# A change to a kernel

A Trainium2 kernel in raw Bass. Each change is traced through the code before it is run; then its result is given, and at the end why.

## The inputs

From the reference program:

~~~python
kernel_name = 'mk_conv_seq_d2_conv_nchw128_r2_482877'
~~~

The reference program's inputs, by name, type and shape:

~~~text
x: float32 [8, 64, 64, 64]
L0_conv_k_td: float32 [9, 64, 64]
L0_conv_k_dt: float32 [9, 64, 64]
L0_conv_k_lr: float32 [9, 64, 64]
L0_conv_k_rl: float32 [9, 64, 64]
L1_conv_gn1_w: float32 [64]
L1_conv_gn1_b: float32 [64]
L1_conv_w_qkv: float32 [384, 64]
L1_conv_w_out: float32 [64, 128]
L1_conv_gn2_w: float32 [64]
L1_conv_gn2_b: float32 [64]
~~~

## The kernel

This version passes the check below. Parts that the changes do not touch are left out, as marked.

~~~python
import numpy as np
import concourse.bass as bass
from concourse import mybir
from contextlib import ExitStack
F32 = mybir.dt.float32
F16 = mybir.dt.float16
ALU = mybir.AluOpType
ACT = mybir.ActivationFunctionType
B, C, H, W = 8, 64, 64, 64
KW = 9
P = 2 * C
J = W // 2
HALO = 2
RJ = J + 2 * HALO
TAPS = 2 * HALO + 1
ROW = B * J
STEPS = H - 1
GROUPS = 2
GB = B // GROUPS
SLOTS = 3
LOW_SCALE = 256.0
PROJ_SCALE = 2.0
BODY = 9
LONG_BODY = 21
RAW_ROWS = 7
RAW_SLOTS = 3
RAW_B = RAW_ROWS * W + 2
assert H == W and STEPS % BODY == 0 and LONG_BODY == RAW_ROWS * RAW_SLOTS and STEPS % LONG_BODY == 0
HEADS, DH = 4, 32
assert HEADS * DH == P
NW = W * J
CHUNK = 512
NCHUNK = NW // CHUNK
UNITS = 2 * NCHUNK
KBANKS = NW // 2 // P
EPS_GN, EPS_ATTN = 1e-5, 1e-6
SUBS = 4
SUB = CHUNK // SUBS
HALVES = slice(0, J // 2), slice(J // 2, J)
BLOCKS = STEPS // BODY
def constants():
    p = np.arange(P)
    head = p // DH
    group = (p % C) // 2
    row = np.arange(SUBS * DH)
    places = SUBS * head[:, None] + (row // DH)[None, :] == (row % DH)[None, :]
    return np.concatenate([np.eye(P), head[:, None] == head[None, :], (group[:, None] == group[None, :]) / 4.0,
                           places], axis=1).astype(np.float32)
def build(nc, x, k_td, k_dt, k_lr, k_rl, gn1_w, gn1_b, w_qkv, w_out, gn2_w, gn2_b, consts, out):
    with ExitStack() as ctx:
        def sb(name, shape, dt=F32):
            return ctx.enter_context(nc.sbuf_tensor(name, shape, dt))
        def sem(name):
            return ctx.enter_context(nc.semaphore(name))
        scan_rows = sb("scan_rows", [P, SLOTS * ROW + B * (W + 2)])
        state = scan_rows[:, 0:SLOTS * ROW].rearrange("p (s b j) -> p s b j", s=SLOTS, b=B)
        parts = sb("parts", [P, 4 * NW], F16)
        nw, nr = 4 * TAPS * P, SLOTS * B * RJ
        w_high, w_low = (parts[:, n * nw:(n + 1) * nw].rearrange("p (s t n) -> p s t n", s=4, t=TAPS) for n in range(2))
        high, low, high_down = (parts[:, 2 * nw + n * nr:2 * nw + (n + 1) * nr]
                                .rearrange("p (s b j) -> p s b j", s=SLOTS, b=B) for n in range(3))
# ... lines 62 to 64 left out
        bank = [ctx.enter_context(nc.psum_tensor(f"bank{n}", [P, 512], F32)) for n in range(8)]
# ... lines 66 to 68 left out
        cols = cols_w[:, :].rearrange("p (w b j) -> p w b j", w=W, b=B)
        raw = cols_w[:, 0:RAW_SLOTS * B * RAW_B].rearrange("p (s b e) -> p s b e", s=RAW_SLOTS, b=B)
        row0 = scan_rows[:, SLOTS * ROW:].rearrange("p (b w) -> p b w", b=B)
        flat_h = rows_h[:, :, :, :].rearrange("p h b j -> p (h b j)")
# ... lines 73 to 75 left out
        yn = sb("yn", [P, 2, NW])
        wts = yn[:, :, :].rearrange("p r n -> p (r n)")[:, 0:4 * TAPS * P].rearrange("p (s t n) -> p s t n", s=4, t=TAPS)
        tok = sb("tok", [P, 2, 512])
        kp = sb("kp", [P, 4, 512])
# ... lines 80 to 89 left out
        part = sb("part", [P, 1])
        half = sb("half", [P, B])
        wl = sb("wl", [P, 3, 2, C])
        wol = sb("wol", [C, P])
        w_two = sb("w_two", [P, 2, P])
        w_two_high = sb("w_two_high", [P, 2, P], F16)
        w_two_low = sb("w_two_low", [P, 2, 2, P], F16)
        two_idents = sb("two_idents", [P, C], F16)
        w_v = sb("w_v", [P, P])
        w_o = sb("w_o", [P, C])
        norm = sb("norm", [P, 4])
        stats = tok[:, :, :].rearrange("p r n -> p (r n)")[:, 0:B * (2 * BLOCKS - 1) * 6]\
            .rearrange("p (b s k) -> p b s k", b=B, s=2 * BLOCKS - 1)
        agg = sb("agg", [P, B, 2])
        dev = sb("dev", [P, B])
        spread = sb("spread", [P, B])
        scale1 = sb("scale1", [P, B])
        bias1 = sb("bias1", [P, 1])
        shift1 = sb("shift1", [P, B])
        acc_g = sb("acc_g", [P, P])
        acc_s = sb("acc_s", [P, 2 * P])
        den_w = sb("den_w", [P, SUBS * DH])
        kv = sb("kv", [P, P])
        mix = sb("mix", [P, C])
        den = sb("den", [P, SUB])
        recip = sb("recip", [P, 2, SUB])
        stats2 = sb("stats2", [P, NCHUNK, 6])
        agg2 = sb("agg2", [P, 2])
        dev2 = sb("dev2", [P, 4])
        scale2 = sb("scale2", [P, 2])
        shift2 = sb("shift2", [P, 2])
        zeroed = sem("zeroed")
        wts_loaded = [sem(f"wts_loaded{k}") for k in range(4)]
        row0_loaded = sem("row0_loaded")
        raw_loaded = [sem(f"raw_loaded{s}") for s in range(RAW_SLOTS)]
        row_ready = [sem(f"row_ready{g}") for g in range(GROUPS)]
        high_ready = [sem(f"high_ready{g}") for g in range(GROUPS)]
        low_ready = [sem(f"low_ready{g}") for g in range(GROUPS)]
        down_ready = [sem(f"down_ready{g}") for g in range(GROUPS)]
        w_high_ready = [sem(f"w_high_ready{k}") for k in range(4)]
        w_low_ready = [sem(f"w_low_ready{k}") for k in range(4)]
        conv_done = [sem(f"conv_done{g}") for g in range(GROUPS)]
        saved = sem("saved")
        stored = sem("stored")
        consts_loaded, norm_loaded, proj_loaded = sem("consts_loaded"), sem("norm_loaded"), sem("proj_loaded")
        wt_done, wt_ready = sem("wt_done"), sem("wt_ready")
        stat_ready, stat_done = sem("stat_ready"), sem("stat_done")
        chain = sem("chain")
        high_part, low_part = sem("high_part"), sem("low_part")
        first_yn, first_high, first_low = sem("first_yn"), sem("first_high"), sem("first_low")
        yn_ready, tok_done, tok_ready = sem("yn_ready"), sem("tok_done"), sem("tok_ready")
        key_done, key_exp, kp_ready, acc_used = sem("key_done"), sem("key_exp"), sem("kp_ready"), sem("acc_used")
        query_done, query_read, qp_ready = sem("query_done"), sem("query_read"), sem("qp_ready")
        acc_read, small_done, small_read = sem("acc_read"), sem("small_done"), sem("small_read")
        recip_ready, normed, norm2 = sem("recip_ready"), sem("normed"), sem("norm2")
        bounced = sem("bounced")
        passed = sem("passed")
        var_ready, scale_ready = sem("var_ready"), sem("scale_ready")
        recip_sent = [sem(f"recip_sent{m}") for m in range(2)]
        normed_last = sem("normed_last")
        proj_done, proj_read = sem("proj_done"), sem("proj_read")
        affine_ready, affine_done, fin_ready = sem("affine_ready"), sem("affine_done"), sem("fin_ready")
        def at_least(eng, s, n):
            if not isinstance(n, int) or n > 0:
                eng.wait_ge(s, n)
        def settled(eng):
            eng.sem_inc(passed, 1)
        def split_weights(eng, k):
            eng.wait_ge(wts_loaded[k], 64)
            eng.tensor_copy(w_high[:, k], wts[:, k]).then_inc(w_high_ready[k], 1)
            eng.wait_ge(w_high_ready[k], 1)
            eng.tensor_tensor(wts[:, k], wts[:, k], w_high[:, k], ALU.subtract).then_inc(w_high_ready[k], 1)
            eng.wait_ge(w_high_ready[k], 2)
            eng.tensor_scalar(w_low[:, k], wts[:, k], LOW_SCALE, None, ALU.mult).then_inc(w_low_ready[k], 1)
        def small_step(b, n):
            if isinstance(b, int):
                return n + 1 if b == 1 else 6 * b - 8 + (n - 3 if b == B + 1 else n + 1)
            return b * 6 + (n - 7)
        def chunk_of(i):
            return slice(i * CHUNK, (i + 1) * CHUNK)
        def has_next(b, cur):
            return cur and not (isinstance(b, int) and b == B - 1)
        def low_of(eng, b, par, d, ready):
            at_least(eng, high_part, 2 * b + (d + 1))
            here, there = slice(d * C, (d + 1) * C), slice((1 - d) * C, (2 - d) * C)
            eng.tensor_tensor(stacked[there, par, d], yn[here, par], stacked[here, par, d], ALU.subtract)\
               .then_inc(ready, 1)
        def batches(eng, body):
            for b in (0, 1):
                body(b, b % 2, True, b >= 1, False)
            with eng.Fori(0, (B - 4) // 2) as n:
                for i in range(2):
                    body(n * 2 + (2 + i), i, True, True, True)
            for b in (B - 2, B - 1):
                body(b, b % 2, True, True, True)
            body(B, 0, False, True, True)
            body(B + 1, 1, False, False, True)
        def spread_heads(m, u):
            src = bounce[m, u * DH:u * DH + HEADS * SUBS, :]
            return bass.AP(tensor=src.tensor, offset=src.offset, ap=[[CHUNK, HEADS], [0, DH], [1, CHUNK]])
        bounce = nc.dram_tensor("bounce", (2, P, SUB), F32).ap()
        block = ctx.enter_context(nc.Block())
        @block.sync
        def _(sp):
            def load_weights(s, k):
                for pi, po, tap, pair in ((0, 0, 0, 0), (1, 1, 0, 0), (1, 0, 1, 0), (0, 1, 1, 1)):
                    n = TAPS - tap
                    sp.dma_start(wts[pi * C:(pi + 1) * C, s, pair:pair + n, po * C:(po + 1) * C],
                                 k[tap:KW:2, :, :].rearrange("t i o -> i t o")).then_inc(wts_loaded[s], 16)
            sp.dma_start(row0[0:C, :, 1:1 + W], x[:, :, 0, :].rearrange("b c w -> c b w")).then_inc(row0_loaded, 16)
            sp.dma_start(row0[C:P, :, 0:W], x[:, :, 0, :].rearrange("b c w -> c b w")).then_inc(row0_loaded, 16)
            sp.wait_ge(zeroed, 1)
            load_weights(0, k_td)
            for n in range(STEPS // RAW_ROWS):
                s = n % RAW_SLOTS
                h0 = 1 + n * RAW_ROWS
                if n >= RAW_SLOTS:
                    for g in range(GROUPS):
                        sp.wait_ge(row_ready[g], 1 + (n - RAW_SLOTS + 1) * RAW_ROWS)
                for half in range(2):
                    sp.dma_start(raw[half * C:(half + 1) * C, s, :, 1 - half:1 - half + RAW_ROWS * W],
                                 x[:, :, h0:h0 + RAW_ROWS, :].rearrange("b c h w -> c b (h w)"))\
                      .then_inc(raw_loaded[s], 16)
                if n == 1:
                    for s_, k in ((1, k_dt), (2, k_lr), (3, k_rl)):
                        load_weights(s_, k)
            sp.dma_start(cst[:, :], consts).then_inc(consts_loaded, 16)
            for d in range(2):
                sp.dma_start(wl[:, :, d, :], w_qkv.rearrange("(t o) c -> o t c", t=3)).then_inc(proj_loaded, 16)
            sp.dma_start(wol[:, :], w_out).then_inc(proj_loaded, 16)
            for n, v in enumerate((gn1_w, gn1_b, gn2_w, gn2_b)):
                for d in range(2):
                    sp.dma_start(norm[d * C:(d + 1) * C, n:n + 1], v.rearrange("(c a) -> c a", a=1))\
                      .then_inc(norm_loaded, 16)
            def broadcast(c, m):
                at_least(sp, recip_ready, 2 * c + m + 1)
                settled(sp)
                at_least(sp, recip_sent[m], 64 * c)
                settled(sp)
                sp.dma_start(bounce[m], recip[:, m, :]).then_inc(bounced, 16)
                at_least(sp, bounced, 16 * (2 * c + m + 1))
                settled(sp)
                at_least(sp, normed, UNITS * c)
                for u in range(4):
                    sp.dma_start(recip_b[:, 4 * m + u, :], spread_heads(m, u)).then_inc(recip_sent[m], 16)
            def store(c, rows, fin=fin):
                for d in range(2):
                    dst = out[bass.ds(c, 1), :, :, :] if not isinstance(c, int) else out[c:c + 1]
                    dst = dst.rearrange("o c (j d) w -> d (o c) j w", d=2)[d]
                    sp.dma_start(dst[:, rows, :], fin[d * C:(d + 1) * C, rows, :]).then_inc(stored, 16)
            for c in range(2):
                for m in range(2):
                    broadcast(c, m)
            with sp.Fori(0, (B - 4) // 2) as n:
                for i in range(2):
                    c = n * 2 + (2 + i)
                    for m in range(2):
                        broadcast(c, m)
                    at_least(sp, fin_ready, n * 2 + (i + 2))
                    settled(sp)
                    store(n * 2 + i, slice(0, J))
            for m in range(2):
                broadcast(B - 2, m)
            sp.wait_ge(fin_ready, B - 2)
            store(B - 4, slice(0, J))
            for m in range(2):
                broadcast(B - 1, m)
            for c in (B - 3, B - 2):
                sp.wait_ge(fin_ready, c + 2)
                store(c, slice(0, J))
            for h, rows in enumerate(HALVES):
                sp.wait_ge(fin_ready, B + 1 + h)
                store(B - 1, rows, fin_last)
            sp.wait_ge(stored, 1 + 32 * (B + 1))
        @block.gpsimd
        def _(pool):
            nc.gpsimd.memset(wts[:, :, TAPS - 1, 0:C], 0.0)
            nc.gpsimd.memset(wts[:, :, 0, C:P], 0.0).then_inc(zeroed, 1)
            nc.gpsimd.memset(high[:, :, :, :], 0.0)
            nc.gpsimd.memset(high_down[:, :, :, :], 0.0)
            nc.gpsimd.memset(low[:, :, :, :], 0.0).then_inc(zeroed, 1)
            for count in (affine_ready, fin_ready, stored):
                pool.sem_inc(count, 1)
            nc.gpsimd.memset(ones[:], 1.0)
            nc.gpsimd.memset(row_of_ones[:], 1.0)
            nc.gpsimd.memset(minus_one[:], -1.0)
            nc.gpsimd.memset(part[:], 1.0 / DH)
            nc.gpsimd.memset(half[:], -0.5)
            nc.gpsimd.memset(w_two_low[:], 0.0).then_inc(zeroed, 1)
            for k in range(1, 4):
                split_weights(pool, k)
            pool.wait_ge(var_ready, 1)
            nc.gpsimd.tensor_tensor(scale1[:, :], dev[:, :], half[:, :], ALU.pow).then_inc(scale_ready, 1)
            pool.wait_ge(scale_ready, 1)
            nc.gpsimd.tensor_scalar(scale1[:, :], scale1[:, :], norm[:, 0:1], 1.0 / PROJ_SCALE, ALU.mult,
                                    ALU.mult).then_inc(scale_ready, 1)
            def normalise_units(b, par, m):
                at_least(pool, recip_sent[m], 64 * b)
                for u in range(4 * m, 4 * m + 4):
                    nc.gpsimd.tensor_tensor(qp[:, 1 - par, u, :], qp[:, 1 - par, u, :], recip_b[:, u, :],
                                            ALU.mult).then_inc(normed, 1)
            def iteration(b, par, cur, prev, pp):
                if cur and prev:
                    normalise_units(b, par, 0)
                if pp:
                    at_least(pool, small_read, small_step(b, 5))
                    nc.gpsimd.tensor_tensor(scale2[:, par:par + 1], dev2[:, 1:2], half[:, 0:1], ALU.pow)\
                        .then_inc(scale_ready, 1)
                    at_least(pool, scale_ready, 2 * b - 1)
                    settled(pool)
                    nc.gpsimd.tensor_scalar(scale2[:, par:par + 1], scale2[:, par:par + 1], norm[:, 2:3], None,
                                            ALU.mult).then_inc(scale_ready, 1)
                    at_least(pool, scale_ready, 2 * b)
                    settled(pool)
                    nc.gpsimd.tensor_scalar(shift2[:, par:par + 1], dev2[:, 3:4], scale2[:, par:par + 1],
                                            norm[:, 3:4], ALU.mult, ALU.add).then_inc(affine_ready, 1)
                if cur and prev:
                    normalise_units(b, par, 1)
                if pp and prev:
                    at_least(pool, affine_done, b - 1)
                    at_least(pool, stored, b * 32 - 63)
                    nc.gpsimd.tensor_tensor(
                        fin[:, :, :].rearrange("p j w -> p w j"),
                        proj[:, par, :].rearrange("p (w j) -> p w j", j=J),
                        cols[:, :, bass.ds(b - 2, 1), :].rearrange("p w o j -> p w (o j)"), ALU.add)\
                        .then_inc(fin_ready, 1)
            batches(pool, iteration)
        @block.tensor
        def _(pe):
            pe.wait_ge(zeroed, 2)
            for k in range(4):
                rows = (1, 64, 128, 191)[k]
                pe.wait_ge(w_low_ready[k], 1)
                with pe.Fori(0, STEPS - BODY + 1, BODY) as s:
                    for u in range(BODY):
                        for g in range(GROUPS):
                            pe.wait_ge(high_ready[g], s + (rows + u))
                            for part_n, (rows_16, ready, w) in enumerate(
                                    ((high, None, w_high), (high_down, down_ready, w_low), (low, low_ready, w_high))):
                                if ready is not None:
                                    pe.wait_ge(ready[g], s + (rows + u))
                                for d in range(TAPS):
                                    last = nc.tensor.matmul(conv[g][u % SLOTS][:, 0:GB * J], w[:, k, d, :],
                                                            rows_16[:, u % SLOTS, g * GB:(g + 1) * GB, d:d + J],
                                                            start=part_n == 0 and d == 0,
                                                            stop=part_n == 2 and d == TAPS - 1)
                            last.then_inc(conv_done[g], 1)
            pe.wait_ge(zeroed, 3)
            pe.wait_ge(consts_loaded, 16)
            pe.wait_ge(proj_loaded, 48)
            for n in range(3):
                nc.tensor.transpose(tok_ps[:, n * P:(n + 1) * P], wl[:, n].rearrange("p d c -> p (d c)"), ident)
            nc.tensor.transpose(acc_ps[:, 0:C], wol[:, :], cst[0:C, 0:C]).then_inc(wt_done, 1)
            for n, v in enumerate((agg[:, :, 0], spread[:, :])):
                pe.wait_ge(stat_ready, n + 1)
                nc.tensor.matmul(small_ps[:, n * B:(n + 1) * B], group_mean, v, start=True, stop=True)\
                    .then_inc(stat_done, 1)
            def token_major(b, par, i):
                first = isinstance(b, int) and b == 0
                if first and i == 0:
                    pe.wait_ge(wt_ready, 2)
                if first and i < NCHUNK - 1:
                    pe.wait_ge(first_low, 2 * i + 2)
                elif first or i == 0:
                    at_least(pe, low_part, 2 * (b + 1))
                at_least(pe, tok_ready, 4 * b + i)
                for n in range(4):
                    at = (4 * i + n) * P
                    for d in range(2):
                        t = nc.tensor.matmul(tok_ps[:, n * P + d * C:n * P + (d + 1) * C],
                                             stacked[:, par, d, at:at + P], two_idents[:, :], start=True, stop=True)
                t.then_inc(tok_done, 1)
            def keys(b, par, i):
                for m in (2 * i, 2 * i + 1):
                    at_least(pe, kp_ready, KBANKS * b + m - 1)
                    nc.tensor.matmul(key_ps[m % 2][:, :], row_of_ones[:, 0:P], row_of_ones[:, :], start=True, stop=False)
                    for n in range(2):
                        at = (2 * m + n) * P
                        for d in range(2):
                            for part_n, w in enumerate((w_two_high[:, 1], w_two_low[:, d, 1])):
                                k = nc.tensor.matmul(key_ps[m % 2][:, (2 * n + d) * P:(2 * n + d + 1) * P],
                                                     stacked[:, par, d, at:at + P], w,
                                                     start=False, stop=n == d == part_n == 1)
                    k.then_inc(key_done, 1)
            def queries(b, par, i):
                for d in range(2):
                    u = 2 * i + d
                    at_least(pe, query_read, UNITS * b + u - 1)
                    for part_n, w in enumerate((w_two_high[:, 0], w_two_low[:, d, 0])):
                        q = nc.tensor.matmul(query_ps[d][:, :], w, stacked[:, par, d, i * CHUNK:(i + 1) * CHUNK],
                                             start=part_n == 0, stop=part_n == 1)
                    q.then_inc(query_done, 1)
            def gather(b, i):
# ... lines 383 to 391 left out
                for n in range(4):
                    last = nc.tensor.matmul(acc_ps[DH * n:DH * (n + 1), P:3 * P], ones[:, :],
                                            kp[:, (2 * i + n // 2) % 4, (n % 2) * 2 * P:(n % 2 + 1) * 2 * P],
                                            start=False, stop=i == 3, skip_group_check=True)
                last.then_inc(acc_used, 1)
            def small(b, n, prev):
                at_least(pe, small_read, small_step(b, n) - 1)
                if n == 0 or not prev and n == 4:
                    at_least(pe, proj_read, NCHUNK * (b - 2) + 2)
                if n == 0:
                    at_least(pe, acc_read, b)
                    for d in range(2):
                        nc.tensor.matmul(small_ps[:, 0:1], acc_s[:, d * P:(d + 1) * P], part[:, :],
                                         start=d == 0, stop=d == 1)
                    last = nc.tensor.matmul(small_ps[:, P:2 * P], w_v[:, :], acc_g[:, :], start=True, stop=True)
                if n == 2:
                    last = nc.tensor.matmul(small_ps[:, 0:C], kv[:, :], w_o[:, :], start=True, stop=True)
                if n >= 4:
                    at_least(pe, stat_ready, 2 * (b - 2) + n - 1)
                    last = nc.tensor.matmul(small_ps[:, 0:1], group_mean, agg2[:, 0:1] if n == 4 else dev2[:, 2:3],
                                            start=True, stop=True)
                last.then_inc(small_done, 1)
            def denominators(b, par, m):
                at_least(pe, small_read, small_step(b, 2 * m + 1) - 1)
                at_least(pe, qp_ready, UNITS * (b - 1) + 4 * m + 4)
                for s in range(SUBS):
                    for u in range(4):
                        last = nc.tensor.matmul(small_ps[DH * u:DH * (u + 1), 0:SUB], den_w[:, s * DH:(s + 1) * DH],
                                                qp[:, 1 - par, 4 * m + u, s * SUB:(s + 1) * SUB],
                                                start=s == 0, stop=s == SUBS - 1)
                last.then_inc(small_done, 1)
            def output(c, cpar, i):
                at_least(pe, proj_read, NCHUNK * c + (0, 0, 1, 3)[i])
                if isinstance(c, int) and c == B - 1:
                    pe.wait_ge(normed_last, 2 * i + 2)
                else:
                    at_least(pe, normed, UNITS * c + 2 * i + 2)
                for d in range(2):
                    last = nc.tensor.matmul(proj_ps[i][d * C:(d + 1) * C, :], mix[:, :],
                                            qp[:, cpar, 2 * i + d, :], start=True, stop=True)
                last.then_inc(proj_done, 1)
            def iteration(b, par, cur, prev, pp):
                for i in range(4):
# ... lines 435 to 455 left out
                    if i == 3 and prev:
                        at_least(pe, small_read, small_step(b, 2))
                        output(b - 1, 1 - par, 0)
                    if cur and i == 3:
                        gather(b, 3)
                    if i == 3 and prev:
                        at_least(pe, small_read, small_step(b, 5 if pp else 3))
                        output(b - 1, 1 - par, 1)
            batches(pe, iteration)
        @block.vector
        def _(dve):
            def row_low_part(slot, g, rows):
                gb = slice(g * GB, (g + 1) * GB)
                dve.wait_ge(row_ready[g], rows)
                nc.vector.tensor_tensor(low[:, slot, gb, HALO:HALO + J], state[:, slot, gb, :],
                                        high[:, slot, gb, HALO:HALO + J], ALU.subtract).then_inc(low_ready[g], 1)
            def start(g, rows, src):
                gb = slice(g * GB, (g + 1) * GB)
                nc.vector.tensor_copy(high[:, 0, gb, HALO:HALO + J], src).then_inc(high_ready[g], 1)
                nc.vector.tensor_copy(state[:, 0, gb, :], src).then_inc(row_ready[g], 1)
                row_low_part(0, g, rows)
            def step(u, g, rows, add, beside):
                slot = (u + 1) % SLOTS
                gb = slice(g * GB, (g + 1) * GB)
                for to, ready in ((high[:, slot, gb, HALO:HALO + J], high_ready), (state[:, slot, gb, :], row_ready)):
                    nc.vector.scalar_tensor_tensor(
                        out=to, in0=conv[g][u % SLOTS][:, 0:GB * J].rearrange("p (b j) -> p b j", b=GB), scalar=0.0, in1=add,
                        op0=ALU.max, op1=ALU.add).then_inc(ready[g], 1)
                beside(g)
                row_low_part(slot, g, rows)
            dve.wait_ge(row0_loaded, 32)
            dve.wait_ge(zeroed, 2)
            for g in range(GROUPS):
                start(g, 1, row0[:, g * GB:(g + 1) * GB, 1:1 + W:2])
            split_weights(dve, 0)
            for k in range(4):
                base = k * STEPS
                save = (1, 65, 128, 191)[k]
                rows = (1, 64, 128, 191)[k]
                if k == 2:
                    dve.wait_ge(saved, 128)
                    for g in range(GROUPS):
                        start(g, rows, cols[:, 0, g * GB:(g + 1) * GB, :])
                body = LONG_BODY if k < 3 else BODY
                def steps(n, stat=None):
                    s = n * body
                    down = n * -body + (H - 2)
                    for u in range(body):
                        if k == 0 and u % RAW_ROWS == 0:
                            dve.wait_ge(raw_loaded[u // RAW_ROWS], n * 32 + 32)
                        dve.wait_ge(saved, s + max(save + u - 2, (1, 0, 0, 190)[k]))
                        for g in range(GROUPS):
                            gb = slice(g * GB, (g + 1) * GB)
                            if k == 0:
                                r = u % RAW_ROWS
                                add = raw[:, u // RAW_ROWS, gb, 1 + r * W:1 + (r + 1) * W:2]
                            elif k == 2:
                                add = cols[:, bass.ds(s + (u + 1), 1), gb, :].rearrange("p o b j -> p (o b) j")
                            else:
                                src = rows_h if k == 1 else cols
                                add = src[:, bass.ds(down - u, 1), gb, :].rearrange("p o b j -> p (o b) j")
                            dve.wait_ge(conv_done[g], s + (base + u + 1))
                            step(u, g, s + (rows + u + 1), add,
                                 lambda g: stat(u, g) if stat is not None and u < B else None)
                if k < 3:
                    with dve.Fori(0, STEPS // body) as n:
                        steps(n)
                else:
                    steps(0)
                    with dve.Fori(1, BLOCKS) as n:
                        def stat(b, g):
                            first, count = ((0, BODY // 2), (BODY // 2, BODY - BODY // 2))[g]
                            nc.vector.bn_stats(stats[:, b, bass.ds(n * 2 + (g - 2), 1), :].rearrange("p o s -> p (o s)"),
                                               cols[:, bass.ds(n * -BODY + (W + first), count), b, :])
                        steps(n, stat)
            def link(ins, count):
                ins.then_inc(chain, 1)
                dve.wait_ge(chain, count)
            dve.wait_ge(saved, 254)
            dve.wait_ge(norm_loaded, 16 * 8)
            nc.vector.tensor_scalar(bias1[:, :], norm[:, 1:2], 1.0 / PROJ_SCALE, None, ALU.mult)
            for b in range(B):
                last = nc.vector.bn_stats(stats[:, b, 2 * BLOCKS - 2, :], cols[:, 0:W - (BLOCKS - 1) * BODY, b, :])
            link(last, 1)
            for b in range(B):
                last = nc.vector.bn_aggr(agg[:, b, :], stats[:, b, :, :].rearrange("p n s -> p (n s)"))
            last.then_inc(stat_ready, 1)
            dve.wait_ge(wt_ready, 1)
            for d in range(2):
                half_p = slice(d * C, (d + 1) * C)
                last = nc.vector.tensor_tensor(w_two_low[half_p, d], w_two[half_p], w_two_high[half_p], ALU.subtract)
            last.then_inc(wt_ready, 1)
            dve.wait_ge(stat_ready, 1)
            dve.wait_ge(stat_done, 1)
# ... lines 550 to 560 left out
            def normalise(b, par):
                at_least(dve, query_done, UNITS * (b - 1))
                one = lambda v: v[:, bass.ds(b, 1)]
                nc.vector.tensor_scalar(yn[:, par, :].rearrange("p (w j) -> p w j", j=J),
                                        cols[:, :, bass.ds(b, 1), :].rearrange("p w o j -> p w (o j)"),
                                        one(scale1), one(shift1), ALU.mult, ALU.add).then_inc(yn_ready, 1)
            def keys(b, i):
                for m in (2 * i, 2 * i + 1):
                    at_least(dve, key_exp, KBANKS * b + m + 1)
                    at_least(dve, acc_used, 4 * b + m // 2 - 1)
                    nc.vector.scalar_tensor_tensor(out=kp[:, m % 4, :], in0=ex[:, m % 2, :], scalar=1.0,
                                                   in1=key_ps[m % 2][:, :], op0=ALU.min, op1=ALU.max)\
                        .then_inc(kp_ready, 1)
            def queries(b, par, i):
                for u in (2 * i, 2 * i + 1):
                    at_least(dve, query_read, UNITS * b + u + 1)
                    at_least(dve, proj_done, NCHUNK * (b - 2) + i + 1)
                    nc.vector.scalar_tensor_tensor(out=qp[:, par, u, :], in0=ex[:, 2 + u % 2, :], scalar=1.0,
                                                   in1=re[:, u % 2, :], op0=ALU.min, op1=ALU.add).then_inc(qp_ready, 1)
# ... lines 580 to 605 left out
            def output_stats(b, par, prev):
                for i in range(NCHUNK):
                    if i == 0 or not prev:
                        at_least(dve, proj_read, NCHUNK * (b - 1) if prev else NCHUNK * (b - 2) + i + 1)
                    last = nc.vector.bn_stats(stats2[:, i, :], proj[:, par, i * CHUNK:(i + 1) * CHUNK])
                last.then_inc(norm2, 1)
                at_least(dve, norm2, b - 1)
                settled(dve)
                nc.vector.bn_aggr(agg2[:, :], stats2[:, :, :].rearrange("p n s -> p (n s)")).then_inc(stat_ready, 1)
# ... lines 615 to 639 left out
                    last_residual(b, par)
            def last_normalised(b, par):
                for u in range(UNITS):
                    if u % 4 == 0:
                        dve.wait_ge(recip_sent[u // 4], 64 * b)
                    nc.vector.tensor_tensor(qp[:, 1 - par, u, :], qp[:, 1 - par, u, :], recip_b[:, u, :],
                                            ALU.mult).then_inc(normed_last, 1)
            def last_residual(b, par):
                for h, rows in enumerate(HALVES):
                    dve.wait_ge(affine_done, b - 1 + h)
                    nc.vector.tensor_tensor(
                        fin_last[:, rows, :].rearrange("p j w -> p w j"),
                        proj[:, par, :].rearrange("p (w j) -> p w j", j=J)[:, :, rows],
                        cols[:, :, b - 2, rows], ALU.add).then_inc(fin_ready, 1)
            for i in range(NCHUNK):
                w = slice(i * CHUNK // J, (i + 1) * CHUNK // J)
                nc.vector.tensor_scalar(yn[:, 0, i * CHUNK:(i + 1) * CHUNK].rearrange("p (w j) -> p w j", j=J),
                                        cols[:, w, 0, :], scale1[:, 0:1], shift1[:, 0:1], ALU.mult, ALU.add)\
                    .then_inc(yn_ready if i == NCHUNK - 1 else first_yn, 1)
                for d in range(2):
                    here, there, n = slice(d * C, (d + 1) * C), slice((1 - d) * C, (2 - d) * C), chunk_of(i)
                    if i == NCHUNK - 1:
                        dve.wait_ge(high_part, d + 1)
                    else:
                        dve.wait_ge(first_high, 2 * i + d + 1)
                    nc.vector.tensor_tensor(stacked[there, 0, d, n], yn[here, 0, n], stacked[here, 0, d, n],
                                            ALU.subtract).then_inc(low_part if i == NCHUNK - 1 else first_low, 1)
            batches(dve, iteration)
        @block.scalar
        def _(act):
            def down(slot, n, between=lambda: None):
                for g in range(GROUPS):
                    gb = slice(g * GB, (g + 1) * GB)
                    act.wait_ge(high_ready[g], n)
                    act.activation(high_down[:, slot, gb, HALO:HALO + J], high[:, slot, gb, HALO:HALO + J], ACT.Copy,
                                   scale=1.0 / LOW_SCALE).then_inc(down_ready[g], 1)
                    if g == 0:
                        between()
                for g in range(GROUPS):
                    act.wait_ge(row_ready[g], n)
            def save(slot, to):
                act.activation(to, state[:, slot, :, :], ACT.Copy).then_inc(saved, 1)
            def scatter(pw, u, n=0):
                ph, jh = u % 2, n * -3 + (H // 2 - 1 - (u + 1) // 2)
                dst = cols_w[ph * C:(ph + 1) * C, :].rearrange("p (w two b j) -> p w two b j", two=2, b=B, j=J)
                dst = dst[:, :, pw, :, bass.ds(jh, 1)].rearrange("p w b o -> p (o b) w")
                s = act.activation(dst, state[pw * C:(pw + 1) * C, (u + 1) % SLOTS, :, :], ACT.Copy)
                if pw == 1:
                    s.then_inc(saved, 1)
            down(0, 1)
            save(0, rows_h[:, 0])
            with act.Fori(0, STEPS - BODY + 1, BODY) as s:
                for u in range(BODY):
                    down((u + 1) % SLOTS, s + (u + 2))
                    save((u + 1) % SLOTS, rows_h[:, bass.ds(s + (u + 1), 1), :, :].rearrange("p o b j -> p (o b) j"))
            scatter(0, -1)
            with act.Fori(0, STEPS // 6) as n:
                for u in range(6):
                    down((u + 1) % SLOTS, n * 6 + (65 + u), lambda: scatter(1, u - 1, n=n))
                    scatter(0, u, n=n)
            for u in range(STEPS - STEPS % 6, STEPS):
# ... lines 701 to 704 left out
            for k, rows in ((2, 129), (3, 192)):
                with act.Fori(0, STEPS // BODY) as n:
                    for u in range(BODY):
                        down((u + 1) % SLOTS, n * BODY + (rows + u))
                        w = n * BODY + (u + 1) if k == 2 else n * -BODY + (W - 2 - u)
                        save((u + 1) % SLOTS, cols[:, bass.ds(w, 1), :, :].rearrange("p o b j -> p (o b) j"))
            act.wait_ge(wt_done, 1)
# ... lines 712 to 719 left out
            def high_of(b, par, d):
                if d == 0:
                    at_least(act, yn_ready, b + 1)
                half_p = slice(d * C, (d + 1) * C)
                act.activation(stacked[half_p, par, d], yn[half_p, par], ACT.Copy).then_inc(high_part, 1)
            def tokens(b, i):
                at_least(act, tok_done, 4 * b + i + 1)
                at_least(act, acc_used, 4 * b + i - 1)
                act.activation(tok[:, i % 2, :], tok_ps[:, :], ACT.Copy).then_inc(tok_ready, 1)
            def gathered(b):
                at_least(act, acc_used, 4 * b)
                at_least(act, small_read, small_step(b, 0) - 1)
                act.activation(acc_g[:, :], acc_ps[:, 0:P], ACT.Copy)
                act.activation(acc_s[:, :], acc_ps[:, P:3 * P], ACT.Copy).then_inc(acc_read, 1)
            def collect(c, cpar, chunks):
                for i in chunks:
                    at_least(act, proj_done, NCHUNK * c + i + 1)
                    if i == 0:
                        at_least(act, fin_ready, c)
                    act.activation(proj[:, cpar, i * CHUNK:(i + 1) * CHUNK], proj_ps[i][:, :], ACT.Copy)\
                       .then_inc(proj_read, 1)
            def iteration(b, par, cur, prev, pp):
# ... lines 742 to 765 left out
                if pp:
                    at_least(act, affine_ready, b)
                    for rows in (slice(0, J),) if prev else HALVES:
                        part_o = proj[:, par, :].rearrange("p (w j) -> p w j", j=J)[:, :, rows]
                        act.activation(part_o, part_o, ACT.Identity, bias=shift2[:, par:par + 1],
# ... lines 771 to 773 left out
            for i in range(NCHUNK):
                act.wait_ge(*((yn_ready, 1) if i == NCHUNK - 1 else (first_yn, i + 1)))
                for d in range(2):
                    half_p = slice(d * C, (d + 1) * C)
                    act.activation(stacked[half_p, 0, d, chunk_of(i)], yn[half_p, 0, chunk_of(i)], ACT.Copy)\
                       .then_inc(high_part if i == NCHUNK - 1 else first_high, 1)
            batches(act, iteration)
_INS = ["x", "L0_conv_k_td", "L0_conv_k_dt", "L0_conv_k_lr", "L0_conv_k_rl", "L1_conv_gn1_w", "L1_conv_gn1_b",
        "L1_conv_w_qkv", "L1_conv_w_out", "L1_conv_gn2_w", "L1_conv_gn2_b"]
def kernel(**inputs):
    import concourse.bacc as bacc
    from concourse.bass_utils import run_bass_kernel_spmd
    nc = bacc.Bacc("TRN2", target_bir_lowering=False, num_devices=1)
    arrays = {name: np.ascontiguousarray(inputs[name]) for name in _INS}
    arrays["consts"] = constants()
    args = [nc.dram_tensor(name, a.shape, mybir.dt.from_np(a.dtype), kind="ExternalInput").ap()
            for name, a in arrays.items()]
    args.append(nc.dram_tensor("out", (B, C, H, W), F32, kind="ExternalOutput").ap())
    build(nc, *args)
    r = run_bass_kernel_spmd(nc, [arrays], core_ids=[0])
    return r.results[0]["out"]
~~~

## The check

Each version is built for the chip and then run in the instruction-level simulator with its race detector on. The run must end, and the outputs must be finite and agree with the reference within bounds. A version can fail by a data race, a semaphore race, a deadlock, NaN or inf, wrong values, a read of memory that it has not written, or a refusal by the build. The simulator fills memory that was never written with NaN and refuses most reads of bytes that still belong to an earlier tile.

## Change 1, to the kernel above

~~~diff
--- before.py
+++ after.py
@@ -24,6 +24,7 @@
 LONG_BODY = 21
 RAW_ROWS = 7
 RAW_SLOTS = 3
+RAW_FIRST = 2
 RAW_B = RAW_ROWS * W + 2
 assert H == W and STEPS % BODY == 0 and LONG_BODY == RAW_ROWS * RAW_SLOTS and STEPS % LONG_BODY == 0
 HEADS, DH = 4, 32
@@ -119,8 +120,10 @@
         scale2 = sb("scale2", [P, 2])
         shift2 = sb("shift2", [P, 2])
         zeroed = sem("zeroed")
+        blanked = sem("blanked")
         wts_loaded = [sem(f"wts_loaded{k}") for k in range(4)]
         row0_loaded = sem("row0_loaded")
+        rest_loaded = sem("rest_loaded")
         raw_loaded = [sem(f"raw_loaded{s}") for s in range(RAW_SLOTS)]
         row_ready = [sem(f"row_ready{g}") for g in range(GROUPS)]
         high_ready = [sem(f"high_ready{g}") for g in range(GROUPS)]
@@ -154,8 +157,14 @@
                 eng.wait_ge(s, n)
         def settled(eng):
             eng.sem_inc(passed, 1)
+        def load_weights(eng, s, k):
+            for pi, po, tap, pair in ((0, 0, 0, 0), (1, 1, 0, 0), (1, 0, 1, 0), (0, 1, 1, 1)):
+                n = TAPS - tap
+                eng.dma_start(wts[pi * C:(pi + 1) * C, s, pair:pair + n, po * C:(po + 1) * C],
+                              k[tap:KW:2, :, :].rearrange("t i o -> i t o")).then_inc(wts_loaded[s], 16)
         def split_weights(eng, k):
             eng.wait_ge(wts_loaded[k], 64)
+            eng.wait_ge(blanked, 1)
             eng.tensor_copy(w_high[:, k], wts[:, k]).then_inc(w_high_ready[k], 1)
             eng.wait_ge(w_high_ready[k], 1)
             eng.tensor_tensor(wts[:, k], wts[:, k], w_high[:, k], ALU.subtract).then_inc(w_high_ready[k], 1)
@@ -191,28 +200,26 @@
         block = ctx.enter_context(nc.Block())
         @block.sync
         def _(sp):
-            def load_weights(s, k):
-                for pi, po, tap, pair in ((0, 0, 0, 0), (1, 1, 0, 0), (1, 0, 1, 0), (0, 1, 1, 1)):
-                    n = TAPS - tap
-                    sp.dma_start(wts[pi * C:(pi + 1) * C, s, pair:pair + n, po * C:(po + 1) * C],
-                                 k[tap:KW:2, :, :].rearrange("t i o -> i t o")).then_inc(wts_loaded[s], 16)
             sp.dma_start(row0[0:C, :, 1:1 + W], x[:, :, 0, :].rearrange("b c w -> c b w")).then_inc(row0_loaded, 16)
             sp.dma_start(row0[C:P, :, 0:W], x[:, :, 0, :].rearrange("b c w -> c b w")).then_inc(row0_loaded, 16)
-            sp.wait_ge(zeroed, 1)
-            load_weights(0, k_td)
+            def load_raw(n, first, last, loaded):
+                s, h0 = n % RAW_SLOTS, 1 + n * RAW_ROWS
+                for half in range(2):
+                    at = 1 - half
+                    sp.dma_start(raw[half * C:(half + 1) * C, s, :, at + first * W:at + last * W],
+                                 x[:, :, h0 + first:h0 + last, :].rearrange("b c h w -> c b (h w)")).then_inc(loaded, 16)
             for n in range(STEPS // RAW_ROWS):
                 s = n % RAW_SLOTS
-                h0 = 1 + n * RAW_ROWS
                 if n >= RAW_SLOTS:
                     for g in range(GROUPS):
                         sp.wait_ge(row_ready[g], 1 + (n - RAW_SLOTS + 1) * RAW_ROWS)
-                for half in range(2):
-                    sp.dma_start(raw[half * C:(half + 1) * C, s, :, 1 - half:1 - half + RAW_ROWS * W],
-                                 x[:, :, h0:h0 + RAW_ROWS, :].rearrange("b c h w -> c b (h w)"))\
-                      .then_inc(raw_loaded[s], 16)
-                if n == 1:
-                    for s_, k in ((1, k_dt), (2, k_lr), (3, k_rl)):
-                        load_weights(s_, k)
+                if s == 0:
+                    load_raw(n, 0, RAW_FIRST, raw_loaded[s])
+                    load_raw(n, RAW_FIRST, RAW_ROWS, rest_loaded)
+                else:
+                    load_raw(n, 0, RAW_ROWS, raw_loaded[s])
+                if 3 <= n < 6:
+                    load_weights(sp, n - 2, (k_dt, k_lr, k_rl)[n - 3])
             sp.dma_start(cst[:, :], consts).then_inc(consts_loaded, 16)
             for d in range(2):
                 sp.dma_start(wl[:, :, d, :], w_qkv.rearrange("(t o) c -> o t c", t=3)).then_inc(proj_loaded, 16)
@@ -263,8 +270,6 @@
             sp.wait_ge(stored, 1 + 32 * (B + 1))
         @block.gpsimd
         def _(pool):
-            nc.gpsimd.memset(wts[:, :, TAPS - 1, 0:C], 0.0)
-            nc.gpsimd.memset(wts[:, :, 0, C:P], 0.0).then_inc(zeroed, 1)
             nc.gpsimd.memset(high[:, :, :, :], 0.0)
             nc.gpsimd.memset(high_down[:, :, :, :], 0.0)
             nc.gpsimd.memset(low[:, :, :, :], 0.0).then_inc(zeroed, 1)
@@ -316,16 +321,18 @@
             batches(pool, iteration)
         @block.tensor
         def _(pe):
-            pe.wait_ge(zeroed, 2)
+            pe.wait_ge(zeroed, 1)
             for k in range(4):
                 rows = (1, 64, 128, 191)[k]
-                pe.wait_ge(w_low_ready[k], 1)
+                pe.wait_ge(w_high_ready[k], 1)
                 with pe.Fori(0, STEPS - BODY + 1, BODY) as s:
                     for u in range(BODY):
                         for g in range(GROUPS):
                             pe.wait_ge(high_ready[g], s + (rows + u))
                             for part_n, (rows_16, ready, w) in enumerate(
                                     ((high, None, w_high), (high_down, down_ready, w_low), (low, low_ready, w_high))):
+                                if part_n == 1 and u == g == 0:
+                                    pe.wait_ge(w_low_ready[k], 1)
                                 if ready is not None:
                                     pe.wait_ge(ready[g], s + (rows + u))
                                 for d in range(TAPS):
@@ -334,7 +341,7 @@
                                                             start=part_n == 0 and d == 0,
                                                             stop=part_n == 2 and d == TAPS - 1)
                             last.then_inc(conv_done[g], 1)
-            pe.wait_ge(zeroed, 3)
+            pe.wait_ge(zeroed, 2)
             pe.wait_ge(consts_loaded, 16)
             pe.wait_ge(proj_loaded, 48)
             for n in range(3):
@@ -483,8 +490,10 @@
                         op0=ALU.max, op1=ALU.add).then_inc(ready[g], 1)
                 beside(g)
                 row_low_part(slot, g, rows)
+            nc.vector.memset(wts[C:P, :, TAPS - 1, 0:C], 0.0)
+            nc.vector.memset(wts[0:C, :, 0, C:P], 0.0).then_inc(blanked, 1)
             dve.wait_ge(row0_loaded, 32)
-            dve.wait_ge(zeroed, 2)
+            dve.wait_ge(zeroed, 1)
             for g in range(GROUPS):
                 start(g, 1, row0[:, g * GB:(g + 1) * GB, 1:1 + W:2])
             split_weights(dve, 0)
@@ -503,6 +512,8 @@
                     for u in range(body):
                         if k == 0 and u % RAW_ROWS == 0:
                             dve.wait_ge(raw_loaded[u // RAW_ROWS], n * 32 + 32)
+                        if k == 0 and u == RAW_FIRST:
+                            dve.wait_ge(rest_loaded, n * 32 + 32)
                         dve.wait_ge(saved, s + max(save + u - 2, (1, 0, 0, 190)[k]))
                         for g in range(GROUPS):
                             gb = slice(g * GB, (g + 1) * GB)
@@ -667,6 +678,7 @@
             batches(dve, iteration)
         @block.scalar
         def _(act):
+            load_weights(act, 0, k_td)
             def down(slot, n, between=lambda: None):
                 for g in range(GROUPS):
                     gb = slice(g * GB, (g + 1) * GB)
~~~

### Trace

1. The hunks, in the diff's order.
   - Adds the constant `RAW_FIRST = 2`.
   - Adds semaphores `blanked` and `rest_loaded`.
   - Moves `load_weights` to build scope with an engine argument. `split_weights` gains `eng.wait_ge(blanked, 1)`.
   - Sync: drops `wait_ge(zeroed, 1)` and the load of set 0. Raw slot 0 is loaded as rows 0..1 on `raw_loaded[0]` and rows 2..6 on `rest_loaded`. Sets 1..3 are loaded at n = 3, 4, 5.
   - Pool: drops two memsets of `wts` and one increment of `zeroed`.
   - PE: `zeroed` waits become 1 and 2. It enters on `w_high_ready[k]`, and `w_low_ready[k]` is awaited at part 1, u = g = 0.
   - Vector: two half-partition memsets of `wts`, `blanked` +1, the `zeroed` wait becomes 1, and a wait on `rest_loaded` at u = 2.
   - Scalar: issues the load of set 0.

2. Does every element of `wts` have a writer? P = 128, C = 64, TAPS = 5.
   - DMA (0,0,0,0) writes partitions 0:64, pairs 0..4, columns 0:64.
   - DMA (1,1,0,0) writes 64:128, pairs 0..4, columns 64:128.
   - DMA (1,0,1,0) has n = 4 and writes 64:128, pairs 0..3, columns 0:64.
   - DMA (0,1,1,1) writes 0:64, pairs 1..4, columns 64:128.
   - The holes are 64:128, pair 4, columns 0:64, and 0:64, pair 0, columns 64:128. The new memsets name `wts[C:P, :, TAPS - 1, 0:C]` and `wts[0:C, :, 0, C:P]`, exactly these, for all four sets.
   - `k[1:9:2]` has 4 taps and `k[0:9:2]` has 5, so the shapes agree.

3. Does losing `sp.wait_ge(zeroed, 1)` leave memset against DMA unordered on the same bytes? The old memsets spanned all 128 partitions and overlapped the DMAs, which required the wait. The new ones touch only the holes of step 2, and no DMA writes a hole. The 256-byte runs are shorter than 512 B, where the Trainium skill's page "DMA: Bandwidth & Descriptors" mentions read-modify-write in the SDMA. The two holes border DMA runs within a partition, but the access patterns themselves name disjoint bytes. No conflict exists between the named accesses.

4. Are the zeros visible to the readers? `split_weights` reads `wts[:, k]` on Vector for k = 0 and on Pool for 1..3, both after `wts_loaded[k]` ≥ 64 and `blanked` ≥ 1. The increment is on the second memset only. Vector's queue is strict FIFO, by the Trainium skill's page on TensorE, and the second memset completes after the first. Vector issues both memsets before its own split, so waiting on `blanked` cannot block it. Start partitions are 64 and 0, with a single output of [64, 4, 64] in SBUF, which is legal for a Vector memset.

5. `zeroed` renumbered. Pool's printed increments are now 1 after `low` (with `high` and `high_down` ahead of it) and 2 after `w_two_low`.
   - PE waits 1 before the convolutions and 2 before the transposes. Vector waits 1 before `start`.
   - Scalar's `down` writes `high_down` after `high_ready[g]`, which Vector raises only after `zeroed` ≥ 1.
   - Vector writes `w_two_low` after `wt_ready` ≥ 1. The printed part of that chain runs through `wt_done`, raised by PE after `zeroed` ≥ 2.
   - Whether a left-out line waits for `zeroed` 3 cannot be read; no printed line does.

6. Scalar's load of set 0. Four DMAs raise `wts_loaded[0]` to 64, and only Scalar raises it now. The waiter asks for the full 64, so no partial count is relied on. `wts` lives in `yn`: 4·5·128 = 2560 of 4096 elements. `yn`'s printed writers come after the scans. Scalar then goes on to `down(0, 1)` without waiting for the DMAs, so no cycle arises: Vector's `start` does not need weights.

7. Raw slot 0 split, first trip. n = 0 gives h0 = 1.
   - Lower half, at = 1: the first DMA writes elements 1..128, the second 129..448.
   - Upper half, at = 0: the first writes 0..127, the second 128..447.
   - Vector at r = 0 reads 1, 3, .., 63; at r = 1 it reads 65, .., 127. Both lie in the first DMAs, and the second DMAs begin at 128 and 129. Could u = 1 overlap the in-flight second DMA? The last element read is 127, so it cannot.
   - At u = 2 the read starts at 129, after `rest_loaded` ≥ 32. At r = 6 it ends at 447, inside the 450 of RAW_B and inside both halves.

8. Counts over trips. Slot 0 is used by n = 0, 3, 6. Each gives `raw_loaded[0]` +32 and `rest_loaded` +32. Vector's trips 0, 1, 2 wait for 32, 64, 96 on both. The last load is n = 6, so the totals are 96.
   - Can trip 1's increments mix with trip 0's wait? n = 3 issues after both `row_ready[g]` ≥ 8. `start` gives 1 and step u = 6 gives 8, which follows Vector's wait on `rest_loaded` at u = 2. The increments are therefore ordered after the earlier wait.
   - The same wait closes write-after-read on slot 0, since row_ready 8 completes the last read of r = 6. n = 6 waits for 29, after u = 6 of trip 1.
   - Slots 1 and 2 keep their old single pair of DMAs.

9. Later weight sets. n = 3, 4, 5 call `load_weights(sp, n - 2, ...)` for sets 1, 2, 3 with k_dt, k_lr, k_rl in that order. The waits before them are row_ready 8, 15, 22, all reached in scan 0. Scan 0 needs only set 0, which Vector splits itself. Pool sits in `split_weights` for 1..3 meanwhile, and its next printed duty is `var_ready`. PE reaches set 1 only after 63 rows. No loop of waits closes.

10. PE's earlier entry. `w_high_ready[k]` is 1 after the copy into `w_high[:, k]` completes and 2 after the subtract. A wait for ≥ 1 is met by the copy alone, since the subtract is issued only after that count. Part 0 reads `w_high` while the subtract also reads it and writes `wts`; two reads do not conflict.
    - Part 1 reads `w_low` at u = g = 0 after `w_low_ready[k]` ≥ 1. Every later read follows on the same engine. In later trips the wait is already satisfied.
    - Does waiting inside an open accumulation group harm it? `start` is only at part 0, d = 0, and nothing else is issued to that bank on PE between, so the written bits stand. The old code already waited there on `down_ready`.

11. Can the scan deadlock at its start? Vector runs `start` for both groups, then the split of set 0. PE part 0 needs the copy, and part 1 needs `w_low` and `down_ready`. Scalar supplies the latter after `high_ready` 1. Vector waits for `conv_done` only after its split. It proceeds.

12. Reuse of `wts` bytes by `yn`. Pool's last reads of set 3 precede `w_low_ready[3]`. PE waits for that before its first `conv_done` of scan 3, and Vector waits for `conv_done` before leaving the scans. The later position of the wait keeps this chain whole.

13. Weighing. The riskiest new access is the read of raw rows 0 and 1 while rows 2..6 land. It is closed by element 127 against 128 and by `dve.wait_ge(rest_loaded, n * 32 + 32)` at u = 2. Next is the unguarded DMA beside the memsets, closed by the exact hole geometry. The only remaining doubt is an unseen wait on `zeroed`. The forecast is that the version passes.

Verdict before the run: it passes the check (chance of passing: 91 in 100).

### Result

The version passed the check. It also gave the right result on a Trainium2 chip.

## Why change 1 passed

A near version failed with a data race:

~~~text
RaceCondition: Serialization hazard (Pool instruction with Q7 core 0 writing SBUF partitions 64-79 then Pool instruction with Q7 core 4 writing SBUF partitions 64-79): the earlier instruction is Pool instruction #5 and engine Pool is only synchronized with Pool instructions through #4 when the current instruction issues; two Q7 cores both reading, or both writing, the same 16 SBUF partitions at the same time can corrupt data and hang the Pool engine (seen on trn2 hardware). Make the Pool engine wait for the earlier instruction's completion before it issues the current one.
Earlier instruction:
[cut]
~~~

From that version to this one:

~~~diff
--- before.py
+++ after.py
@@ -121,4 +121,5 @@
         shift2 = sb("shift2", [P, 2])
         zeroed = sem("zeroed")
+        blanked = sem("blanked")
         wts_loaded = [sem(f"wts_loaded{k}") for k in range(4)]
         row0_loaded = sem("row0_loaded")
@@ -164,4 +165,5 @@
         def split_weights(eng, k):
             eng.wait_ge(wts_loaded[k], 64)
+            eng.wait_ge(blanked, 1)
             eng.tensor_copy(w_high[:, k], wts[:, k]).then_inc(w_high_ready[k], 1)
             eng.wait_ge(w_high_ready[k], 1)
@@ -269,6 +271,4 @@
         @block.gpsimd
         def _(pool):
-            nc.gpsimd.memset(wts[C:P, :, TAPS - 1, 0:C], 0.0)
-            nc.gpsimd.memset(wts[0:C, :, 0, C:P], 0.0).then_inc(zeroed, 1)
             nc.gpsimd.memset(high[:, :, :, :], 0.0)
             nc.gpsimd.memset(high_down[:, :, :, :], 0.0)
@@ -322,5 +322,5 @@
         @block.tensor
         def _(pe):
-            pe.wait_ge(zeroed, 2)
+            pe.wait_ge(zeroed, 1)
             for k in range(4):
                 rows = (1, 64, 128, 191)[k]
@@ -342,5 +342,5 @@
                                                             stop=part_n == 2 and d == TAPS - 1)
                             last.then_inc(conv_done[g], 1)
-            pe.wait_ge(zeroed, 3)
+            pe.wait_ge(zeroed, 2)
             pe.wait_ge(consts_loaded, 16)
             pe.wait_ge(proj_loaded, 48)
@@ -491,6 +491,8 @@
                 beside(g)
                 row_low_part(slot, g, rows)
+            nc.vector.memset(wts[C:P, :, TAPS - 1, 0:C], 0.0)
+            nc.vector.memset(wts[0:C, :, 0, C:P], 0.0).then_inc(blanked, 1)
             dve.wait_ge(row0_loaded, 32)
-            dve.wait_ge(zeroed, 2)
+            dve.wait_ge(zeroed, 1)
             for g in range(GROUPS):
                 start(g, 1, row0[:, g * GB:(g + 1) * GB, 1:1 + W:2])
~~~

The easiest place to break was the zeroing of the two holes in `wts`. They lie on opposite partition halves, so one memset must start at `C`, which is 64. The version does it on Vector: `nc.vector.memset(wts[C:P, :, TAPS - 1, 0:C], 0.0)`, then the `0:C` one with `.then_inc(blanked, 1)`. `eng.wait_ge(blanked, 1)` makes both users of `split_weights` wait for the zeros.

The near version issued the same pair on Pool. Q7 cores count from the operand's start partition, so in the memset of `wts[C:P, ...]` core 0 writes partitions 64-79. A later Pool memset starting at 0, likely `high`, gives those partitions to core 4. No Pool wait stood between them. That matches the message's core 0, then core 4, on 64-79; it names instruction #5 but the pair's lines are cut. In this version Pool's printed memsets and weight splits start at partition 0, so each core keeps its own partitions.

The original kernel's Pool memsets of `wts` covered all 128 partitions, which protected it. Those full-height memsets overlapped the weight DMAs and needed `sp.wait_ge(zeroed, 1)`; the exact holes overlap none.

The trace in hindsight. The forecast was right. Steps 2, 3, 4, 7 and 8 decided it: hole geometry, zeros before readers, and the raw split.

Recounted: holes at pair 4 and pair 0; element 127 against 128 and 129; slot 0 totals of 96; waits 8, 15, 22 and 29. All agree with the code.

The trace missed the core assignment. Step 4 found start partitions 64 and 0 legal on Vector, but no step asked what the same starts would do on Pool, or checked that Pool's remaining writes keep one core per 16 partitions.

Step 5 left open an unseen wait for `zeroed` 3; the pass settles it, in the simulator and on the chip.

To carry over. When full-height Pool writes are narrowed to partition ranges, recount which Q7 core serves each 16 partitions from each operand's start, and look for a Pool wait before the next Pool instruction that gives them to another core. If the writes move to another engine, check that a semaphore covers every reader.
